# A change to a kernel

A Trainium2 kernel in Tile. Each change is traced through the code before it is run; then its result is given, and at the end why.

## The inputs

From the reference program:

~~~python
kernel_name = 'mk_gnn_ffn_d1_gnn_r8_8e7c6c'
def setup_inputs(seed: int=0):
    np.random.seed(seed)
    _w = jnp.asarray
    def _rec_inputs():
        import jax
        import jax.numpy as jnp
        _gk = jax.random.key(seed)
        x = -0.0002117 + 1 * jax.random.normal(jax.random.fold_in(_gk, 1), (6250, 256), jnp.float32)
        src = jax.random.randint(jax.random.fold_in(_gk, 2), (100000,), 0, 6250, jnp.int32)
        dst = jnp.minimum((6250 * jax.random.uniform(jax.random.fold_in(_gk, 3), (100000,)) ** 2.0).astype(jnp.int32), 49999)
        _o = jnp.argsort(dst, stable=True)
        src = src[_o]
        dst = dst[_o]
        edge_attr_2 = jax.random.uniform(jax.random.fold_in(_gk, 11), (100000, 2), jnp.float32, 0.0, 1)
        return (x, src, dst, edge_attr_2)
    x, src, dst, edge_attr_2 = _rec_inputs()
    def _L0_gnn_setup():
        import jax, jax.numpy as jnp
        import numpy as np
        N_NODES = 12500
        N_EDGES = 200000
        IN_FEATS = 256
        OUT_FEATS = 64
        NUM_HEADS = 4
        key = jax.random.key(seed)
        k_h, k_adj, k_dir, k_wf, k_wr, k_af = jax.random.split(key, 6)
        h = jax.random.normal(k_h, (N_NODES, IN_FEATS), dtype=jnp.float32)
        adj = jax.random.randint(k_adj, (2, N_EDGES), 0, N_NODES, dtype=jnp.int64)
        bit = jax.random.randint(k_dir, (N_EDGES,), 0, 2).astype(jnp.float32)
        direction = jnp.stack([bit, 1.0 - bit], axis=1)
        s_w = float(np.sqrt(6.0 / (IN_FEATS + OUT_FEATS)))
        s_a = float(np.sqrt(6.0 / (NUM_HEADS + OUT_FEATS)))
        W_forward = jax.random.uniform(k_wf, (OUT_FEATS, IN_FEATS), jnp.float32, -s_w, s_w)
        W_reverse = jax.random.uniform(k_wr, (OUT_FEATS, IN_FEATS), jnp.float32, -s_w, s_w)
        attn_forward = jax.random.uniform(k_af, (1, NUM_HEADS, OUT_FEATS), jnp.float32, -s_a, s_a)
        return {'h': h, 'adj': adj, 'direction': direction, 'W_forward': W_forward, 'W_reverse': W_reverse, 'attn_forward': attn_forward}
    _L0_gnn_all = _L0_gnn_setup()
    _L0_gnn_in = {k: v for k, v in _L0_gnn_all.items() if k in ('W_forward', 'W_reverse', 'attn_forward')}
    del _L0_gnn_all
    def _L0_ffn_setup():
        import math
        import jax, jax.numpy as jnp
        import numpy as np
        CAPACITY_FACTOR = 1.25
        key = jax.random.key(seed)
        ks = jax.random.split(key, 5)
        B, L, D, F, E = (8, 1024, 256, 1024, 8)
        h = jax.random.normal(ks[0], (B, L, D), dtype=jnp.float32)
        gate_w = jax.random.normal(ks[1], (D, E), dtype=jnp.float32) * 0.02
        gate_b = jnp.zeros((E,), dtype=jnp.float32)
        w1 = jax.random.normal(ks[2], (E, D, F), dtype=jnp.float32) * (1.0 / math.sqrt(D))
        b1 = jnp.zeros((E, F), dtype=jnp.float32)
        w2 = jax.random.normal(ks[3], (E, F, D), dtype=jnp.float32) * (1.0 / math.sqrt(F))
        b2 = jnp.zeros((E, D), dtype=jnp.float32)
        return {'h': h, 'gate_w': gate_w, 'gate_b': gate_b, 'w1': w1, 'b1': b1, 'w2': w2, 'b2': b2}
    _L0_ffn_all = _L0_ffn_setup()
    _L0_ffn_in = {k: v for k, v in _L0_ffn_all.items() if k in ('gate_w', 'gate_b', 'w1', 'b1', 'w2', 'b2')}
    del _L0_ffn_all
    return {'x': x, 'src': src, 'dst': dst, 'edge_attr_2': edge_attr_2, 'L0_gnn_W_forward': _L0_gnn_in['W_forward'], 'L0_gnn_W_reverse': _L0_gnn_in['W_reverse'], 'L0_gnn_attn_forward': _L0_gnn_in['attn_forward'], 'L0_ffn_gate_w': _L0_ffn_in['gate_w'], 'L0_ffn_gate_b': _L0_ffn_in['gate_b'], 'L0_ffn_w1': _L0_ffn_in['w1'], 'L0_ffn_b1': _L0_ffn_in['b1'], 'L0_ffn_w2': _L0_ffn_in['w2'], 'L0_ffn_b2': _L0_ffn_in['b2']}
~~~

## The kernel

This version passes the check below. Parts that the changes do not touch are left out, as marked.

~~~python
from contextlib import ExitStack
import concourse.bass as bass
import concourse.tile as tile
from concourse import mybir
from concourse._compat import with_exitstack
from concourse.masks import make_identity
F32 = mybir.dt.float32
I32 = mybir.dt.int32
AF = mybir.ActivationFunctionType
OP = mybir.AluOpType
AX = mybir.AxisListType
P = 128
# ... lines 13 to 31 left out
):
    nc = tc.nc
    N, D = x.shape
    NE = src.shape[0]
    _, H, O = attn.shape
    E, _, FF = w1.shape
    DC, FC = D // P, FF // P
    EPS = 1e-5
    CAP = max(1, -((-5 * N) // (4 * E)))
    CH = 7
    NT = -(-N // P)
# ... lines 43 to 51 left out
    MS = O + H
    ROW = 2 * MS
# ... lines 54 to 58 left out
    const = ctx.enter_context(tc.tile_pool(name="const", bufs=1))
# ... lines 60 to 63 left out
    before = const.tile([P, P], F32, name="before")
# ... lines 65 to 73 left out
    eps_t = const.tile([P, 1], F32, name="eps_t")
    nc.vector.memset(eps_t, EPS)
# ... lines 76 to 81 left out
    node_tab = dram.tile([N, ROW], F32, name="node_tab")
# ... lines 83 to 85 left out
    def zero_rows(t, rows, cols):
        n = rows * cols // P
        assert n * P == rows * cols
        flat = t[0:rows, :].rearrange("r c -> (r c)").rearrange("(p n) -> p n", p=P)
        w = zeros.shape[1]
        for c in range(0, n, w):
            nc.sync.dma_start(flat[:, c:min(c + w, n)], zeros[:, :min(w, n - c)])
    def load_nodes(t, c):
        r0 = c * CH * P
        if c < NCK - 1:
            nc.sync.dma_start(t, x[r0:r0 + CH * P, :].rearrange("(n p) d -> p n d", p=P))
            return
        nc.vector.memset(t[96:P, CH - 1, :], 0.0)
        r1 = (NT - 1) * P
        nc.sync.dma_start(t[:, :CH - 1, :], x[r0:r1, :].rearrange("(n p) d -> p n d", p=P))
        nc.sync.dma_start(t[:LAST, CH - 1, :], x[r1:N, :])
# ... lines 102 to 109 left out
    def layernorm(pool, h, t):
        st = pool.tile([P, CH, nc.vector.BN_STATS_DIM], F32, name="ln_st")
        mv = pool.tile([P, CH, nc.vector.BN_AGGR_DIM], F32, name="ln_mv")
        for n in range(CH):
            nc.vector.bn_stats(st[:, n, :], t[:, n, :])
            nc.vector.bn_aggr(mv[:, n, :], st[:, n, :])
        sd = pool.tile([P, CH], F32, name="ln_sd")
        nc.scalar.activation(sd, mv[:, :, 1], AF.Sqrt, bias=eps_t)
        rs = pool.tile([P, CH], F32, name="ln_rs")
        nc.vector.reciprocal(rs, sd)
        for n in range(CH):
            nc.vector.tensor_scalar(h[:, n, :], t[:, n, :], mv[:, n, 0:1], rs[:, n:n + 1],
                                    op0=OP.subtract, op1=OP.mult)
# ... lines 123 to 129 left out
    with tc.tile_pool(name="p1", bufs=2) as p1, \
            tc.tile_pool(name="ps1", bufs=2, space=bass.MemoryType.PSUM) as ps1:
        wcat = p1.tile([P, DC, ROW], F32, name="wcat", bufs=1)
        an = p1.tile([H, O], F32, name="an", bufs=1)
# ... lines 134 to 136 left out
        at = p1.tile([O, H], F32, name="at", bufs=1)
        nc.vector.tensor_copy(at, pa)
        for k, w in enumerate((w_fwd, w_rev)):
            wn = p1.tile([O, D], F32, name="wn")
# ... lines 141 to 148 left out
        for c in range(NCK):
            xt = p1.tile([P, CH, D], F32, name="xt", bufs=3)
            load_nodes(xt, c)
            h = p1.tile([P, CH, D], F32, name="h")
            layernorm(p1, h, xt)
            nt = p1.tile([P, CH, ROW], F32, name="nt")
            for n in range(CH):
                ht = transpose_rows(ps1, p1, h, n, nc.scalar.copy)
                pn = ps1.tile([P, ROW], F32, name="pn")
                for d in range(DC):
                    nc.tensor.matmul(pn, ht[:, d, :], wcat[:, d, :], start=(d == 0), stop=(d == DC - 1))
                nc.vector.tensor_copy(nt[:, n, :], pn)
            store_nodes(node_tab, nt, c)
# ... lines 162 to 191 left out
    nc.vector.tensor_scalar(away, dstf, trf, -1.0, op0=OP.subtract, op1=OP.mult)
# ... lines 193 to 196 left out
    with tc.tile_pool(name="p2", bufs=4) as p2:
        for g, (j0, j1) in enumerate(groups):
            n = j1 - j0
            gt = p2.tile([P, G, ROW], F32, name="gt")
# ... lines 201 to 204 left out
            fw, rv = gt[:, :n, 0:MS], gt[:, :n, MS:ROW]
# ... lines 206 to 216 left out
            nc.vector.scalar_tensor_tensor(s, s, 0.2, s, op0=OP.mult, op1=OP.max)
            nc.vector.tensor_reduce(gmax[:, g, :], s.rearrange("p j h -> p h j"), AX.X, OP.max)
    with tc.tile_pool(name="p3", bufs=2) as p3, \
            tc.tile_pool(name="ps3", bufs=2, space=bass.MemoryType.PSUM) as ps3:
# ... lines 221 to 227 left out
        for g, (j0, j1) in enumerate(groups):
# ... lines 229 to 250 left out
            nc.vector.scalar_tensor_tensor(off[:, :n], cnt[:, :n], 1.0, away[:, j0:j1],
                                           op0=OP.min, op1=OP.mult)
# ... lines 253 to 290 left out
    nc.vector.tensor_scalar(base, rank, -float(CAP), float(CAP * E), op0=OP.mult, op1=OP.add)
# ... lines 292 to 298 left out
    with tc.tile_pool(name="p4", bufs=2) as p4, \
            tc.tile_pool(name="ps4", bufs=2, space=bass.MemoryType.PSUM) as ps4:
        for c in range(NCK):
            n0, n1 = c * CH, (c + 1) * CH
            r0 = n0 * P
            load_nodes(x2[c], c)
# ... lines 305 to 314 left out
            nc.vector.reciprocal(den, den)
# ... lines 316 to 344 left out
            nc.vector.reciprocal(prob, prob)
# ... lines 346 to 357 left out
            slot = p4.tile([P, CH], F32, name="slot")
# ... lines 359 to 361 left out
            nc.vector.scalar_tensor_tensor(has, pos, float(CAP), valid[:, n0:n1],
                                           op0=OP.is_le, op1=OP.mult)
# ... lines 364 to 368 left out
            nc.vector.scalar_tensor_tensor(tmp, slot, -float(NSLOT), has, op0=OP.add, op1=OP.mult)
# ... lines 370 to 378 left out
    with tc.tile_pool(name="p5", bufs=2) as p5, \
            tc.tile_pool(name="ps5", bufs=2, space=bass.MemoryType.PSUM) as ps5:
# ... lines 381 to 391 left out
        for e in range(E):
# ... lines 393 to 408 left out
            for f in range(FC):
                hf = p5.tile([P, CAP], F32, name="hf", bufs=12)
                for a, b in spans:
# ... lines 412 to 415 left out
                    nc.scalar.activation(hf[:, a:b], ph[:, :b - a], AF.Relu,
                                         bias=b1t[:, e * FC + f:e * FC + f + 1])
# ... lines 418 to 420 left out
                py = ps5.tile([P, D], F32, name="py")
# ... lines 422 to 431 left out
    with tc.tile_pool(name="p6", bufs=2) as p6:
        for c in range(NCK):
# ... lines 434 to 442 left out
            nc.vector.tensor_scalar(fin, t, 0.0, 0.0, op0=OP.mult, op1=OP.is_equal)
# ... lines 444 to 466 left out
):
    nc = tc.nc
    N, D = x.shape
    NE = src.shape[0]
    _, H, O = attn.shape
    E, _, FF = w1.shape
    DC, FC = D // P, FF // P
    EPS = 1e-5
    CAP = max(1, -((-5 * N) // (4 * E)))
    CH = 7
    NT = -(-N // P)
# ... lines 478 to 480 left out
    MS = O + H
    ROW = 2 * MS
    ACC = H * O + H
    ET = -(-NE // P)
    EFULL = NE // P
    EREST = NE - EFULL * P
# ... lines 487 to 506 left out
    chunks = [list(range(t, t + CK)) for t in range(NT - CK, 0, -CK)] + [[0]]
    LASTS = (37, 17, 5, 0)
    ROUTE_AT = 9
    flags = ctx.enter_context(tc.tile_pool(name="flags", bufs=1))
    bad_i = flags.tile([1, 1], I32, name="bad_i")
    dram = ctx.enter_context(tc.tile_pool(name="dram", bufs=1, space=bass.MemoryType.DRAM))
    node_tab = dram.tile([N, ROW], F32, name="node_tab")
    sums = dram.tile([TROWS, ACC], F32, name="sums")
    x2_d = dram.tile([NT * P, D], F32, name="x2_d")
    BW = 2 * D + 2
    bufs = [dram.tile([n + NT * P, BW], F32, name=f"buf{p}") for p, n in enumerate(SLOTS)]
    ybufs = [dram.tile([n, D], F32, name=f"ybuf{p}") for p, n in enumerate(SLOTS[:-1])]
    fast = ctx.enter_context(ExitStack())
    const = fast.enter_context(tc.tile_pool(name="const", bufs=1))
    wpool = fast.enter_context(tc.tile_pool(name="wexp", bufs=2))
    ident = const.tile([P, P], F32, name="ident")
    make_identity(nc, ident)
    behind_row = const.tile([P, P], F32, name="behind_row")
    nc.gpsimd.memset(behind_row, 1.0)
    nc.gpsimd.affine_select(out=behind_row, in_=behind_row, compare_op=OP.is_ge, fill=0.0, base=0,
                            pattern=[[-1, P]], channel_multiplier=1)
    last_row = const.tile([P, P], F32, name="last_row")
    nc.gpsimd.memset(last_row, 1.0)
    nc.gpsimd.affine_select(out=last_row, in_=last_row, compare_op=OP.is_ge, fill=0.0, base=1 - P,
                            pattern=[[0, P]], channel_multiplier=1)
    ones = const.tile([P, P], F32, name="ones")
    nc.vector.memset(ones, 1.0)
    eps_t = const.tile([P, 1], F32, name="eps_t")
    nc.vector.memset(eps_t, EPS)
    zeros = const.tile([P, 1024], F32, name="zeros")
    nc.vector.memset(zeros, 0.0)
    no_edge = const.tile([P, 1], F32, name="no_edge")
    nc.gpsimd.memset(no_edge, 0.0)
    nc.gpsimd.affine_select(out=no_edge, in_=no_edge, compare_op=OP.is_ge, fill=-1e30,
                            base=EREST - 1, pattern=[[0, 1]], channel_multiplier=-1)
    iq = const.tile([P, P], I32, name="iq")
    nc.gpsimd.iota(iq, pattern=[[1, P]], base=0, channel_multiplier=0)
    lane = const.tile([P, P], F32, name="lane")
    nc.vector.tensor_copy(lane, iq)
    def load_nodes(t, tiles):
        n, r0 = len(tiles), tiles[0] * P
        if tiles[-1] < NT - 1:
            nc.sync.dma_start(t, x[r0:r0 + n * P, :].rearrange("(n p) d -> p n d", p=P))
            return
        nc.vector.memset(t[96:P, n - 1, :], 0.0)
        r1 = (NT - 1) * P
        nc.sync.dma_start(t[:, :n - 1, :], x[r0:r1, :].rearrange("(n p) d -> p n d", p=P))
        nc.sync.dma_start(t[:LAST, n - 1, :], x[r1:N, :])
    def store_nodes(to, t, tiles):
        n, r0 = len(tiles), tiles[0] * P
        if tiles[-1] < NT - 1:
            nc.sync.dma_start(to[r0:r0 + n * P, :].rearrange("(n p) d -> p n d", p=P), t)
            return
        r1 = (NT - 1) * P
        if n > 1:
            nc.sync.dma_start(to[r0:r1, :].rearrange("(n p) d -> p n d", p=P), t[:, :n - 1, :])
        nc.sync.dma_start(to[r1:N, :], t[:LAST, n - 1, :])
    def moments(pool, t, k):
        st = pool.tile([P, k, nc.vector.BN_STATS_DIM], F32, name="ln_st")
        mv = pool.tile([P, k, nc.vector.BN_AGGR_DIM], F32, name="ln_mv")
        for n in range(k):
            nc.vector.bn_stats(st[:, n, :], t[:, n, :])
            nc.vector.bn_aggr(mv[:, n, :], st[:, n, :])
        sd = pool.tile([P, k], F32, name="ln_sd")
        nc.scalar.activation(sd, mv[:, :, 1], AF.Sqrt, bias=eps_t)
        return mv, sd
    def normalized(pool, h, t, mv, sd, k):
        rs = pool.tile([P, k], F32, name="ln_rs")
        nc.vector.reciprocal(rs, sd)
        for n in range(k):
            nc.vector.tensor_scalar(h[:, n, :], t[:, n, :], mv[:, n, 0:1], rs[:, n:n + 1],
                                    op0=OP.subtract, op1=OP.mult)
    edges = fast.enter_context(ExitStack())
    ep = edges.enter_context(tc.tile_pool(name="edges", bufs=1))
    EW = EB * P
    srci = ep.tile([P, EW], I32, name="srci")
    ea = ep.tile([P, 2, EW], F32, name="ea")
    local = ep.tile([P, ET], F32, name="local")
    carry_from = ep.tile([P, NG], F32, name="carry_from")
    base_i = ep.tile([1, NG], I32, name="base_i")
    wrong = ep.tile([P, 8], F32, name="wrong")
    prep = ctx.enter_context(ExitStack())
    pp = prep.enter_context(tc.tile_pool(name="prep", bufs=1))
# ... lines 590 to 609 stand in the diff
        BF = EFULL // P
        RT = EFULL - BF * P
        nc.vector.memset(raw_s[:, BF, :], 0)
        nc.vector.memset(raw_d[:, BF, :], N - 1)
        nc.vector.memset(raw_a[:, BF, :], 0.0)
        nc.vector.memset(wrong, 0.0)
# ... lines 616 to 626 stand in the diff
        at = p1.tile([O, H], F32, name="at", bufs=1)
        nc.vector.tensor_copy(at, pa)
        for k, wn in enumerate(wns):
            for d in range(DC):
                pw = ps1.tile([P, O], F32, name="pw")
                nc.tensor.transpose(pw, wn[:, d * P:(d + 1) * P], ident[:O, :O])
                nc.vector.tensor_copy(wcat[:, d, k * MS:k * MS + O], pw)
                pv = ps1.tile([P, H], F32, name="pw")
                nc.tensor.matmul(pv, wn[:, d * P:(d + 1) * P], at, start=True, stop=True)
                nc.vector.tensor_copy(wcat[:, d, k * MS + O:(k + 1) * MS], pv)
        fs = p1.tile([P, EB, P], F32, name="fs", bufs=1)
        fd = p1.tile([P, EB, P], F32, name="fd", bufs=1)
        nc.gpsimd.tensor_copy(fs, raw_s)
        nc.gpsimd.tensor_copy(fd, raw_d)
        aa = raw_a.rearrange("p b (e k) -> p b e k", k=2)
        turned = [(b0, to, of, copy) for b0 in range(0, EB, 4) for to, of, copy in (
            (ea[:, 0], aa[:, :, :, 0], nc.scalar.copy), (ea[:, 1], aa[:, :, :, 1], nc.scalar.copy),
            (srci, fs, nc.vector.tensor_copy), (dstf, fd, nc.scalar.copy))]
        def turn_edges():
            b0, to, of, copy = turned.pop(0)
            b1_ = min(b0 + 4, EB)
            k = b1_ - b0
            pt = ps1.tile([P, 4, P], F32, name="pti")
# ... lines 650 to 682 stand in the diff
            nt = hs[c][1]
            pn = ps1.tile([P, 2, ROW], F32, name="pn")
            for n in range(k):
                for d in range(DC):
                    nc.tensor.matmul(pn[:, n, :], ht[:, n, d, :], wcat[:, d, :], start=(d == 0), stop=(d == DC - 1))
            nc.scalar.copy(nt[:, n0:n0 + k, :], pn[:, :k, :])
            if n0 + k == len(parts[c]):
                store_nodes(node_tab, nt[:, :n0 + k, :], parts[c])
                del hs[c]
        ready = []
        def prepare():
            tops = pp.tile([P, NG + 1], F32, name="tops")
            nc.vector.memset(tops, float(N - 1))
            pf = ps1.tile([P, NG], F32, name="pw")
            nc.tensor.matmul(pf[:, 0:NL], last_row, dstf[:, HEAD - 1:MID - 1:GB], start=True, stop=True)
            nc.tensor.matmul(pf[:, NL:NL + GF + 1], last_row, dstf[:, MID - 1:TOP:GT], start=True, stop=True)
            nc.vector.tensor_copy(tops[:, 0:NL + GF + 1], pf[:, 0:NL + GF + 1])
            under, top = tops[:, 0:NG], tops[:, 1:NG + 1]
            begin = pp.tile([P, NG], F32, name="begin")
            nc.vector.tensor_scalar(begin, top, float(P - 1), None, op0=OP.subtract)
            regions = [r for r in ((HEAD, MID, 0, NL), (MID, TOP, NL, NL + GF), (TOP, ET, NL + GF, NG)) if r[0] < r[1]]
            def less(to, of, by):
                for i0, i1, g0, g1 in regions:
                    j = (i1 - i0) // (g1 - g0)
                    nc.vector.tensor_sub(to[:, i0:i1].rearrange("p (g j) -> p g j", j=j),
                                         of[:, i0:i1].rearrange("p (g j) -> p g j", j=j),
                                         by[:, g0:g1].unsqueeze(2).to_broadcast([P, g1 - g0, j]))
            nc.vector.tensor_copy(local[:, 0:HEAD], dstf[:, 0:HEAD])
            less(local, dstf, begin)
            t0 = pp.tile([P, ET], F32, name="t0")
            less(t0, dstf, under)
            for i0, i1, g0, g1 in regions:
                nc.vector.tensor_scalar(carry_from[:, g0:g1], t0[:, i0:i1:(i1 - i0) // (g1 - g0)], 0.0, None, op0=OP.is_equal)
            base_f = pp.tile([1, NG], F32, name="base_f")
            nc.vector.tensor_scalar(base_f, begin[0:1, :], 0.0, float(N - P), op0=OP.max, op1=OP.min)
            nc.vector.tensor_copy(base_i, base_f)
            nc.vector.tensor_scalar(t0[:, 0:HEAD], local[:, 0:HEAD], 1.0, None, op0=OP.add)
            for i0, i1, g0, g1 in regions:
                j = (i1 - i0) // (g1 - g0)
                nc.vector.tensor_scalar(t0[:, i0:i1:j], t0[:, i0:i1:j], 1.0, None, op0=OP.add)
            nc.vector.tensor_reduce(wrong[:, 0:1], t0, AX.X, OP.min)
            nc.vector.tensor_scalar(wrong[:, 0:1], wrong[:, 0:1], 1.0, None, op0=OP.is_lt)
            nc.vector.tensor_reduce(wrong[:, 1:2], local, AX.X, OP.max)
            nc.vector.tensor_scalar(wrong[:, 1:2], wrong[:, 1:2], float(P - 1), None, op0=OP.is_gt)
            high = pp.tile([P, NG], F32, name="high")
            nc.vector.tensor_sub(high, top, under)
            nc.vector.tensor_reduce(wrong[:, 2:3], high, AX.X, OP.max)
            nc.vector.tensor_scalar(wrong[:, 2:3], wrong[:, 2:3], float(P - 1), None, op0=OP.is_gt)
            nc.vector.tensor_reduce(wrong[:, 3:4], high, AX.X, OP.min)
            nc.vector.tensor_scalar(wrong[:, 3:4], wrong[:, 3:4], 0.0, None, op0=OP.is_lt)
            nc.vector.tensor_reduce(wrong[:, 4:5], begin, AX.X, OP.min)
            nc.vector.tensor_scalar(wrong[:, 4:5], wrong[:, 4:5], 0.0, None, op0=OP.is_lt)
            nc.vector.tensor_scalar(wrong[:, 5:6], tops[:, 0:1], float(P - 1), None, op0=OP.is_gt)
            nr = 0
            for tiles in chunks[:-1]:
                low = tiles[0] * P
                g = max((g for g, (i0, i1) in enumerate(groups) if i0 <= tiles_of(low, -1)), default=0)
                nc.vector.tensor_scalar(t0[:, nr:nr + 1], tops[:, g:g + 1], float(low), None, op0=OP.is_ge)
# ... lines 741 to 754 stand in the diff
            for n0 in range(0, len(parts[c]), 2):
                k = min(2, len(parts[c]) - n0)
                pt = ps1.tile([P, 2, DC, P], F32, name="pt")
                for n in range(k):
                    for d in range(DC):
                        nc.tensor.transpose(pt[:, n, d, :], h[:, n0 + n, d * P:(d + 1) * P], ident)
                ht = p1.tile([P, 2, DC, P], F32, name="ht", bufs=3)
                nc.scalar.copy(ht[:, :k], pt[:, :k])
                if held:
                    product()
# ... lines 765 to 770 stand in the diff
    prep.close()
    def clear(p, r):
        nc.sync.dma_start(bufs[p][r:r + 512, 0:D].rearrange("(p n) d -> p n d", n=4),
                          zeros.rearrange("p (n d) -> p n d", n=4))
    def clear_last():
        J = SLOTS[NP - 1] // P
        for j in range(0, J, 2):
            nc.sync.dma_start(bufs[NP - 1][j * P:(j + 2) * P, D:BW].rearrange("(p n) k -> p n k", n=2),
                              zeros[:, 0:2 * (D + 2)].rearrange("p (n k) -> p n k", k=D + 2))
    clears = [(p, r) for p in range(NP) for r in range(0, SLOTS[p], 512)]
    nc.sync.dma_start(sums[N:TROWS, :], zeros[0:TROWS - N, 0:ACC])
    nc.sync.dma_start(sums[0:P, :], zeros[:, 0:ACC])
    assert TOP < ET and (TOP - HEAD) % GB == 0
    order = [(TOP, ET)] + [(i, i + GB) for i in range(TOP - GB, HEAD - 1, -GB)]
    order += [(i, min(i + GB, HEAD)) for i in range(0, HEAD, GB)]
    NB = len(order)
    done_at = [max(ROUTE_AT - 1, next(b for b, (i0, i1) in enumerate(order) if i0 <= groups[r][0])) for r in ready]
    done_at.append(NB - 1)
    gmax = ep.tile([P, NB, H], F32, name="gmax")
    shift = ep.tile([P, H], F32, name="shift")
    gw = ep.tile([P, DC, E], F32, name="gw")
    nc.scalar.dma_start(gw, gate_w.rearrange("(c p) e -> p c e", p=P))
    gb = ep.tile([P, E], F32, name="gb")
    nc.scalar.dma_start(gb, bass.AP(tensor=gate_b.tensor, offset=gate_b.offset, ap=[[0, P], [1, E]]))
    b2b = ep.tile([P, E, D], F32, name="b2b")
    nc.scalar.dma_start(b2b, bass.AP(tensor=b2.tensor, offset=b2.offset, ap=[[0, P], [D, E], [1, D]]))
    b1t = ep.tile([P, E * FC], F32, name="b1t")
    with tc.tile_pool(name="pb1", bufs=1) as pb1, \
            tc.tile_pool(name="psb", bufs=1, space=bass.MemoryType.PSUM) as psb:
        b1n = pb1.tile([E * FC, P], F32, name="b1n")
        nc.scalar.dma_start(b1n, b1.rearrange("e (c p) -> (e c) p", p=P))
        pbt = psb.tile([P, E * FC], F32, name="pbt")
        nc.tensor.transpose(pbt, b1n, ident[:E * FC, :E * FC])
        nc.vector.tensor_copy(b1t, pbt)
        ii = pb1.tile([P, NT], I32, name="ii")
        nc.gpsimd.iota(ii[:, :E], pattern=[[-1, E]], base=E, channel_multiplier=0)
        rank = ep.tile([P, E], F32, name="rank")
        nc.vector.tensor_copy(rank, ii[:, :E])
        ij = pb1.tile([P, NT], I32, name="ij")
        nc.gpsimd.iota(ij, pattern=[[P, NT]], base=0, channel_multiplier=1)
        own = ep.tile([P, NT], F32, name="own")
        nc.vector.tensor_copy(own, ij)
        valid = ep.tile([P, NT], F32, name="valid")
        nc.vector.tensor_scalar(valid, own, float(N), None, op0=OP.is_lt)
    carry = ep.tile([P, E], F32, name="carry")
    nc.vector.memset(carry, 0.0)
    done = ep.tile([P, E], F32, name="done")
    nc.vector.memset(done, 0.0)
    lead = ep.tile([P, E], F32, name="lead")
    hots = ep.tile([P, NT, E], F32, name="hots")
    place = ep.tile([P, NT], F32, name="place")
    prob = ep.tile([P, NT], F32, name="prob")
    to_get = ep.tile([P, NT], I32, name="to_get")
    to_put = ep.tile([P, NT], I32, name="to_put")
    tinies = ep.tile([P, len(chunks), H], F32, name="tinies")
    least = ep.tile([P, len(chunks), H], F32, name="least")
    late_by = ep.tile([P, NP + 1, E], F32, name="late_by")
    puts = [[] for _ in PASS]
    turns = [ep.tile([P, P], F32, name=f"turn{k}") for k in range(4)]
    for t in turns:
        nc.vector.memset(t, 0.0)
    with tc.tile_pool(name="p4", bufs=1) as p4, tc.tile_pool(name="p5", bufs=2) as p5, \
            tc.tile_pool(name="ps2", bufs=1, space=bass.MemoryType.PSUM) as ps2, \
            tc.manual_schedule(), ExitStack() as last_pools:
        edge_pools = ExitStack()
        p2 = edge_pools.enter_context(tc.tile_pool(name="p2", bufs=2))
        fixed = ps2.tile([P, P + H + 2 * (2 + H) * GB], F32, name="fixed")
        nc.vector.tensor_copy(fixed[:, 0:P], lane)
        lane_p, shift_p = fixed[:, 0:P], fixed[:, P:P + H]
        def turn(b, k0, k1):
            o = P + H + b % 2 * (2 + H) * GB
            return fixed[:, o + k0 * GB:o + k1 * GB]
        def spread(t):
            pm = ps2.tile([P, H, P], F32, name="pm", tag="acc", bufs=4)
            for hd in range(H):
                nc.tensor.transpose(pm[:, hd, :], t[:, hd:hd + 1].to_broadcast([P, P]), ident)
            return pm
        def term(to, nb, got):
            top = p4.tile([P, H], F32, name="top_s")
            nc.vector.tensor_reduce(top, gmax[:, 0:nb, :].rearrange("p b h -> p h b"), AX.X, OP.max)
# ... lines 851 to 859 left out
            nc.vector.tensor_scalar(to, to, 1e-10, None, op0=OP.mult)
# ... lines 861 to 864 left out
        def gathers(b):
            i0, i1 = order[b]
            gts[b] = p2.tile([P, GB, ROW], F32, name="gt", bufs=3)
            for i in range(i0, i1):
# ... lines 869 to 871 left out
                if i - i0 >= GT and pool_work:
                    pool_work.pop(0)()
        def messages(b):
            i0, i1 = order[b]
            n = i1 - i0
            gt = gts.pop(b)
# ... lines 878 to 882 left out
            for a0 in range(0, n, GT):
# ... lines 884 to 886 left out
                nc.vector.tensor_mul(rv[:, :k, :], gt[:, a0:a1, MS:ROW],
# ... lines 888 to 891 left out
            nc.vector.scalar_tensor_tensor(s, m[:, :n, O:MS], 0.2, m[:, :n, O:MS],
                                           op0=OP.mult, op1=OP.max)
# ... lines 894 to 968 left out
        def route(c, p):
# ... lines 970 to 975 left out
            load_nodes(x2, tiles)
# ... lines 977 to 986 left out
            nc.vector.tensor_scalar(den, part[:, :, H * O:ACC], 0.0, 3e38, op0=OP.is_equal, op1=OP.mult)
# ... lines 988 to 990 left out
            nc.vector.reciprocal(den, den)
# ... lines 992 to 996 left out
            mv, sd = moments(p4, x2, k)
            yield 0.0
            normalized(p4, h, x2, mv, sd, k)
# ... lines 1000 to 1038 left out
            for n in reversed(range(k)):
# ... lines 1040 to 1045 left out
            nc.vector.reciprocal(prob[:, n0:n1], prob[:, n0:n1])
            nc.vector.tensor_copy(hx[:, :, 2 * D + 1], prob[:, n0:n1])
            nc.vector.tensor_mul(ex, hot, every(lead, k))
            slot = p4.tile([P, CK], F32, name="slot")[:, :k]
# ... lines 1050 to 1069 left out
        def begin_pass(p):
            nc.vector.tensor_scalar(lead, rank, -float(PASS[p]), float(SLOTS[p] - 1), op0=OP.mult, op1=OP.add)
# ... lines 1072 to 1111 left out
        def columns(i):
            S = PASS[jobs[i][0]]
            xe = xs.pop(i)
# ... lines 1115 to 1124 left out
        def outputs(py, i, j0, k):
# ... lines 1126 to 1135 left out
            if e == E - 1 and j0 + k == J and p < NP - 1:
                tiles = list(range(LASTS[p], LASTS[p - 1] if p else NT))
# ... lines 1138 to 1141 left out
        def last_outputs(y, xe, e):
# ... lines 1143 to 1145 left out
            nc.vector.tensor_scalar(to, number, 0.0, float(2 * N), op0=OP.is_equal, op1=OP.mult)
# ... lines 1147 to 1151 left out
        def weighted(to, y, w, x2, k):
            nc.vector.scalar_tensor_tensor(to, y, w, x2, op0=OP.mult, op1=OP.add, accum_out=finite[:, k:k + 1])
# ... lines 1154 to 1160 left out
        def experts():
# ... lines 1162 to 1165 left out
            for i, (p, e) in enumerate(jobs):
# ... lines 1167 to 1178 left out
                for f0 in range(0, FC, FB):
# ... lines 1180 to 1184 left out
                    for f in range(f0, f0 + FB):
                        nc.scalar.activation(hf[:, f, :S], ph[:, f - f0, :], AF.Relu,
                                             bias=b1t[:, e * FC + f:e * FC + f + 1])
# ... lines 1188 to 1196 left out
                    py = ps2.tile([P, 2, D], F32, name="py", tag="acc", bufs=4)[:, :k, :]
# ... lines 1198 to 1207 left out
        def fetch_outputs():
            p, tiles = due.pop(0)
# ... lines 1210 to 1218 left out
        def finish():
            tiles, yg, xr = fetched.pop(0)
# ... lines 1221 to 1246 left out
        def step_routing():
            nonlocal credit
            while routing:
                cost = next(routing[0], None)
                if cost is None:
                    routing.pop(0)
# ... lines 1253 to 1265 left out
        for b in range(NB + 1):
# ... lines 1267 to 1302 left out
            if wait_pass and not pool_work:
                taken["rows"] = wait_pass.pop() + 1
# ... lines 1305 to 1331 left out
        nc.vector.scalar_tensor_tensor(near, least, 2.0 ** -20, near, op0=OP.mult, op1=OP.subtract)
# ... lines 1333 to 1339 left out
        def write_last():
            rows, xe = scatters.pop(0)
# ... lines 1342 to 1361 left out
        nc.vector.tensor_scalar(finite, finite, 0.0, 0.0, op0=OP.mult, op1=OP.is_equal)
# ... lines 1363 to 1397 left out
~~~

## The check

Each version is built for the chip and then run in the instruction-level simulator with its race detector on. The run must end, and the outputs must be finite and agree with the reference within bounds. A version can fail by a data race, a semaphore race, a deadlock, NaN or inf, wrong values, a read of memory that it has not written, or a refusal by the build. The simulator fills memory that was never written with NaN and refuses most reads of bytes that still belong to an earlier tile. Tile gives a tile its slot at its first write; tiles of one tag take their slots in the order in which the code first writes them, while other ready work may be reordered; a deadlock over slots is found when the kernel is built.

## Change 1, to the kernel above

~~~diff
--- before.py
+++ after.py
@@ -590,20 +590,23 @@
     dstf = pp.tile([P, EW], F32, name="dstf")
     with tc.tile_pool(name="p1", bufs=2) as p1, \
             tc.tile_pool(name="ps1", bufs=2, space=bass.MemoryType.PSUM) as ps1, tc.manual_schedule():
+        parts = [list(range(0, 2)), list(range(2, CH))] + [list(range(c, c + CH)) for c in range(CH, NT, CH)]
+        xts, sds, hs = {}, {}, {}
+        def load_part(c):
+            if c < len(parts):
+                xts[c] = p1.tile([P, CH, D], F32, name="xt", bufs=4)[:, :len(parts[c]), :]
+                load_nodes(xts[c], parts[c])
+        load_part(0)
         an = p1.tile([H, O], F32, name="an", bufs=1)
         nc.sync.dma_start(an, attn[0])
         wns = []
         for w in (w_fwd, w_rev):
             wns.append(p1.tile([O, D], F32, name="wn"))
             nc.sync.dma_start(wns[-1], w)
-        parts = [list(range(0, 2)), list(range(2, CH))] + [list(range(c, c + CH)) for c in range(CH, NT, CH)]
-        xts, sds, hs = {}, {}, {}
-        def load_part(c):
-            if c < len(parts):
-                xts[c] = p1.tile([P, CH, D], F32, name="xt", bufs=4)[:, :len(parts[c]), :]
-                load_nodes(xts[c], parts[c])
-        for c in range(4):
+        for c in range(1, 4):
             load_part(c)
+        warm = p1.tile([P, 1], F32, name="warm", bufs=1)
+        nc.scalar.activation(warm, eps_t, AF.Sqrt)
         raw_s = p1.tile([P, EB, P], I32, name="raw_s", bufs=1)
         raw_d = p1.tile([P, EB, P], I32, name="raw_d", bufs=1)
         raw_a = p1.tile([P, EB, 2 * P], F32, name="raw_a", bufs=1)
@@ -616,11 +619,40 @@
         for t, a, w in ((raw_s, src, 1), (raw_d, dst, 1), (raw_a, edge_attr, 2)):
             flat = a if w == 1 else a.rearrange("e k -> (e k)")
             w *= P
-            nc.scalar.dma_start(t[:, 0:BF, :], flat[0:BF * P * w].rearrange("(b q e) -> q b e", q=P, e=w))
-            nc.scalar.dma_start(t[0:RT, BF, :],
+            nc.sync.dma_start(t[:, 0:BF, :], flat[0:BF * P * w].rearrange("(b q e) -> q b e", q=P, e=w))
+            nc.sync.dma_start(t[0:RT, BF, :],
                                 flat[BF * P * w:EFULL * w].rearrange("(q e) -> q e", e=w))
-            nc.scalar.dma_start(t[RT:RT + 1, BF, 0:EREST * w // P],
+            nc.sync.dma_start(t[RT:RT + 1, BF, 0:EREST * w // P],
                                 flat[EFULL * w:].rearrange("(q e) -> q e", q=1))
+        def statistics(c):
+            k = len(parts[c])
+            st = p1.tile([P, CH, nc.vector.BN_STATS_DIM], F32, name="st")
+            mv = p1.tile([P, CH, nc.vector.BN_AGGR_DIM], F32, name="mv", bufs=3)
+            for n in range(k):
+                nc.vector.bn_stats(st[:, n, :], xts[c][:, n, :])
+                nc.vector.bn_aggr(mv[:, n, :], st[:, n, :])
+            sds[c] = mv, p1.tile([P, CH], F32, name="sd", bufs=3)
+        def deviations(c):
+            mv, sd = sds[c]
+            k = len(parts[c])
+            nc.scalar.activation(sd[:, :k], mv[:, :k, 1], AF.Sqrt, bias=eps_t)
+        def normal(c):
+            mv, sd = sds.pop(c)
+            k = len(parts[c])
+            rs = p1.tile([P, CH], F32, name="rs")
+            nc.vector.reciprocal(rs[:, :k], sd[:, :k])
+            h = p1.tile([P, CH, D], F32, name="h")
+            xt = xts.pop(c)
+            for n in reversed(range(k)):
+                if n > 4:
+                    nc.gpsimd.tensor_scalar(h[:, n, :], xt[:, n, :], mv[:, n, 0:1], rs[:, n:n + 1],
+                                            op0=OP.subtract, op1=OP.mult)
+            for n in range(min(k, 5)):
+                nc.vector.tensor_scalar(h[:, n, :], xt[:, n, :], mv[:, n, 0:1], rs[:, n:n + 1],
+                                        op0=OP.subtract, op1=OP.mult)
+            hs[c] = h, p1.tile([P, CH, ROW], F32, name="nt")
+        statistics(0)
+        deviations(0)
         wcat = p1.tile([P, DC, ROW], F32, name="wcat", bufs=1)
         pa = ps1.tile([O, H], F32, name="pw")
         nc.tensor.transpose(pa, an, ident[:H, :H])
@@ -650,33 +682,6 @@
             for b in range(b0, b1_):
                 nc.tensor.transpose(pt[:, b - b0, :], of[:, b, :], ident)
             copy(to[:, b0 * P:b1_ * P].rearrange("p (b q) -> p b q", b=k), pt[:, :k, :])
-        def statistics(c):
-            k = len(parts[c])
-            st = p1.tile([P, CH, nc.vector.BN_STATS_DIM], F32, name="st")
-            mv = p1.tile([P, CH, nc.vector.BN_AGGR_DIM], F32, name="mv", bufs=3)
-            for n in range(k):
-                nc.vector.bn_stats(st[:, n, :], xts[c][:, n, :])
-                nc.vector.bn_aggr(mv[:, n, :], st[:, n, :])
-            sds[c] = mv, p1.tile([P, CH], F32, name="sd", bufs=3)
-        def deviations(c):
-            mv, sd = sds[c]
-            k = len(parts[c])
-            nc.scalar.activation(sd[:, :k], mv[:, :k, 1], AF.Sqrt, bias=eps_t)
-        def normal(c):
-            mv, sd = sds.pop(c)
-            k = len(parts[c])
-            rs = p1.tile([P, CH], F32, name="rs")
-            nc.vector.reciprocal(rs[:, :k], sd[:, :k])
-            h = p1.tile([P, CH, D], F32, name="h")
-            xt = xts.pop(c)
-            for n in reversed(range(k)):
-                if n > 4:
-                    nc.gpsimd.tensor_scalar(h[:, n, :], xt[:, n, :], mv[:, n, 0:1], rs[:, n:n + 1],
-                                            op0=OP.subtract, op1=OP.mult)
-            for n in range(min(k, 5)):
-                nc.vector.tensor_scalar(h[:, n, :], xt[:, n, :], mv[:, n, 0:1], rs[:, n:n + 1],
-                                        op0=OP.subtract, op1=OP.mult)
-            hs[c] = h, p1.tile([P, CH, ROW], F32, name="nt")
         held = []
         def product():
             c, n0, k, ht = held.pop(0)
@@ -741,14 +746,15 @@
                 nr += 1
                 ready.append(g)
             nc.vector.tensor_reduce(wrong[:, 6:7], t0[:, 0:nr], AX.X, OP.max)
-        for c in (0, 1):
-            statistics(c)
-            deviations(c)
+        normal(0)
+        statistics(1)
+        deviations(1)
         for c in range(len(parts)):
-            normal(c)
             load_part(c + 4)
-            if c + 2 < len(parts):
-                statistics(c + 2)
+            if c:
+                normal(c)
+                if c + 2 < len(parts):
+                    statistics(c + 2)
             if c == len(parts) - 1:
                 prepare()
             h = hs[c][0]
@@ -765,6 +771,8 @@
                 held.append((c, n0, k, ht))
                 if c and turned:
                     turn_edges()
+            if not c:
+                statistics(2)
             if c + 2 < len(parts):
                 deviations(c + 2)
         product()
~~~

### Trace

1. The hunks in order.
- Hunk 1a: `parts`, the dicts and `load_part` move up, and `load_part(0)` now precedes the loads of `an` and `wns`. Tag `xt` (4 slots), sync queue.
- Hunk 1b: `for c in range(1, 4)` issues the other three loads. New tile `warm` [128,1], written by a ScalarE Sqrt of `eps_t`.
- Hunk 2a: the edge loads `raw_s`, `raw_d`, `raw_a` move from the scalar queue to the sync queue.
- Hunk 2b: `statistics`, `deviations`, `normal` are defined earlier, and `statistics(0)`, `deviations(0)` run before `wcat`. Tags `st`, `mv`, `sd`.
- Hunk 3: the old definitions go.
- Hunk 4: `normal(0)`, `statistics(1)`, `deviations(1)` precede the loop. In the loop `load_part(c + 4)` now comes before `normal(c)`, which runs only for `c` above 0. Tags `xt`, `h`, `rs`.
- Hunk 5: `statistics(2)` moves to the end of trip 0.

2. Sizes. N = 6250 gives NT = 49 and LAST = 6250 - 48·128 = 106. With `CH = 7`, `parts` is tiles 0-1, tiles 2-6, then 7-13, 14-20, 21-27, 28-34, 35-41, 42-48. That is 8 parts, numbered 0 to 7, with lengths 2, 5, 7, 7, 7, 7, 7, 7. The last part holds tile 48, so `load_nodes` takes its tail path only for part 7. The lines between 478 and 506 that are left out could rebind `CH`, but the diff's `range(c, c + CH)` over 49 tiles fits 7.

3. Is `warm` legal and initialised? Its input `eps_t` is written by `nc.vector.memset(eps_t, EPS)` before this block. The operand is [128,1] SBUF, fp32, with default scale and bias. The output is never read. Growth is 4 bytes per partition before padding. Closed.

4. Do the moved edge loads keep their order with the memsets? `nc.vector.memset(raw_s[:, BF, :], 0)` and its two companions still precede the loads in the code, and the loads overwrite parts of block BF. Tile tracks that write-after-write across engines and emits the wait. A plain copy is legal from SP as from ACT. On the sync queue these loads follow `load_part(3)`, and the memsets on VectorE are preceded by nothing that waits for a later sync instruction among the printed lines. Closed.

5. Are names bound before use? `statistics(0)` reads `xts[0]`, filled by `load_part(0)`. `deviations(0)` reads `sds[0]`. `normal(0)` pops both and sets `hs[0]`, which trip 0 reads as `hs[c][0]`. Trip 0 ends with `statistics(2)` and then `deviations(2)`. Trip 1 runs `normal(1)`, `statistics(3)` and later `deviations(3)`. Trip 5 reaches `statistics(7)`, and trips 6 and 7 skip it. Every part gets statistics, deviation and normalisation once. The values would be the same as before.

6. Do `mv` and `sd`, three slots each, suffice? At `statistics(2)` parts 0, 1 and 2 fill three slots. `statistics(3)` needs the slot of `mv` 0, whose last reader is in `normal(0)`, issued before the loop. `statistics(4)` follows `normal(1)` in trips 2. In general `statistics(c + 2)` follows `normal(c - 1)`. Closed by `normal(c - 1)` standing above `statistics(c + 2)`, one trip earlier or, for `c` of 1, before the loop. `st` is consumed inside its own call.

7. `h` and `nt` have two slots. `normal(2)` takes the slot of `h` 0, last read by the transposes of trip 0. `nt` 2 is first written by a `product()` in trip 2, after `store_nodes` of `nt` 0, which is issued in trip 1. These are in the right order on each engine.

8. `xt` has four slots. Before the loop parts 0 to 3 occupy all four. Trip 0 issues `load_part(4)`, which needs the slot of part 0. Its last readers are in `normal(0)`, which already stands before the loop. This one closes.

9. Trip 1 now runs `load_part(5)` and then `normal(1)`. The live tiles are parts 1, 2, 3 and 4, so part 5 needs the slot of part 1. The readers of part 1 that release it are the `tensor_scalar` calls in `normal(1)`, which come after the load in the code. Earlier, `normal(c)` came first. Is it a cycle? The load is on the sync queue: `nc.sync.dma_start(t, ...)`. It would wait for VectorE, which goes on to `normal(1)`. That needs `xt` 1 (loaded earlier on sync), `sd` 1 from ScalarE and a free `h` slot. None of these waits for an instruction behind the load on sync. If order is held only per engine, trip 1 gets through. If the manual order is held across engines, the build is stuck already here.

10. Trip 2: `load_part(6)` needs the slot of part 2, which `normal(2)` releases. The load stalls the sync queue, while VectorE and GpSimd (tiles 5 and 6, `if n > 4`) run `normal(2)`. The store of `nt` 0, issued in trip 1, is ahead of the load on sync and its product is already issued. No per-engine cycle here either.

11. Trip 3: `load_part(7)` needs the slot of part 3, still to be read by `normal(3)`. Part 7 ends at tile 48 = NT - 1, so `load_nodes` does not return early. Its first write is `nc.vector.memset(t[96:P, n - 1, :], 0.0)`, with n = 7. This is a VectorE instruction, and it needs the slot.

12. Which instructions release the slot? In `normal(3)` tiles 0 to 4 of part 3 are read by `nc.vector.tensor_scalar(h[:, n, :], xt[:, n, :], ...)`, also on VectorE. In program order they follow the memset on the same queue. The memset waits for reads that are queued behind it. The Trainium skill states that the VectorE queue is strict FIFO, so an emitted stream in this order can never advance.

13. Could the scheduler swap them? Other ready work may be reordered in general, and then `normal(3)` could go ahead of the memset. But this block is opened with `tc.manual_schedule()`, under which the author lays out the order by hand (the software pipelining in `held` and `turned` only makes sense so). Its exact definition is not printed, and this remains the one way out. If order is kept on an engine, the cycle is certain on every run, and it needs no timing.

14. Could the slot be free for another reason? Part 0's slot goes to part 4, part 1's to part 5, part 2's to part 6. Those are read only in trips 4, 5 and 6. All four slots are held at trip 3 by parts 3, 4, 5 and 6. `bufs=4` was not raised. No slot is free.

15. Remaining places. Transposes and `product()` are untouched, `turn_edges` still starts at c = 1, and `prepare()` still follows `normal(7)`, so PSUM tags keep their order. No data race arises, since Tile waits for the slot and does not overwrite it.

16. Weighing. The one fault is the exchange of `load_part(c + 4)` with `normal(c)` for c of 1 and above. Under a build that orders all engines together it sticks at trip 1; under per-engine order it sticks at trip 3, on the VectorE memset of part 7. Both forms are a deadlock over the `xt` slots, to be found at the build. Only free reordering inside the manual block would let it pass. The forecast is a deadlock.

Verdict before the run: it deadlocks (chance of passing: 14 in 100).

### Result

The version deadlocked.

~~~text
DeadlockException: Deadlock detected!
Tile xt_430 (needed by I-432, InstDMACopy from kernel.py::553) is waiting for a slot of tag 'xt' (without tag= or offset=, a tile's tag is its name) of pool 'p1' (bufs=4); all of that tag's slots are held by xt_136, xt_217, xt_244, xt_329.
If the tiles on a line above must be live at the same time, raise bufs= for their tag or give some of them another tag.
  line 1401, in kernel: with _tile.TileContext(nc) as tc:
~~~

## Trying a fix

Steps 11, 12 and 14: `xt_430` is part 7, since line 553 is the tail-path load I-432. The holders `xt_136`, `xt_217`, `xt_244`, `xt_329` fit parts 3 to 6. `normal(c)` must precede `load_part(c + 4)` again; raising `bufs=4` would cost SBUF.

~~~diff
--- before.py
+++ after.py
@@ -751,9 +751,9 @@
         deviations(1)
         for c in range(len(parts)):
-            load_part(c + 4)
             if c:
                 normal(c)
-                if c + 2 < len(parts):
-                    statistics(c + 2)
+            load_part(c + 4)
+            if c and c + 2 < len(parts):
+                statistics(c + 2)
             if c == len(parts) - 1:
                 prepare()
~~~

In trip 3 the reads of part 3 now precede the VectorE memset of part 7, so the slot frees itself; trips 1 and 2 gain the same order. No tile or buffer is added. The early first load, `warm`, the sync-queue edge loads and the early `normal(0)` stay. What remains is a fault that the deadlock hid: a race around the moved edge loads. That does not look likely. Chance of passing: 90 in 100.

The patched version passed the check.

The pass confirms that placing `normal(c)` before `load_part(c + 4)` removes the deadlock, and that the check finds nothing hidden behind it; the patched version was not run on a chip. The patch cures the fault. In trips 1 to 3 it gives up only the load's earlier place in the code, where its slot was not yet free. `bufs=5` is another place, at 7,168 bytes more per partition; whether that fits is untested.

## Why change 1 failed

The rule: under the manual schedule an engine keeps the order of the code, so a tile's first write must not stand ahead of reads on the same engine that free its slot, nor ahead of anything on its engine that those reads, on whatever engine, wait for. The message states the wait for a slot; the order comes from the code. Before change 1, `normal(c)` stood above `load_part(c + 4)` in every trip, which protected the tail memset of part 7.

On a chip. The build stops while the instructions are being ordered, so no program exists and nothing reaches a chip.

The trace in hindsight. Steps 11 and 12 decided it, and step 14 closed the way out through a free slot.

Step 14 is false in "Those are read only in trips 4, 5 and 6": `statistics(4)`, `statistics(5)` and `statistics(6)` read parts 4, 5 and 6 in trips 2, 3 and 4. The conclusion that no slot is free stands.

The result settles the doubts of steps 9 and 13: trips 1 and 2 got through, and the manual block did not move `normal(3)` ahead. Step 11's memset as an instruction that needs the slot is read from the code, since the message names a DMA; the pass of the patched version agrees with it but does not single it out. That trips 1 and 2 got through, where the load is a DMA alone, points to the memset as well.

To carry over. When a prefetch is moved above the step that frees its slot in a manually scheduled loop, check every branch of the load helper, the tail trip above all, for a first write on the same engine as the freeing reads, or ahead of something on its engine that those reads wait for.
